# A change to a kernel

A Trainium2 kernel in raw Bass for eight cores. Each change is traced through the code before it is run; then its result is given, and at the end why.

## The inputs

From the reference program:

~~~python
kernel_name = 'mk_seq_postln_d1_jaxref_1024_d87385'
def setup_inputs(seed: int = 0):
    np.random.seed(seed)
    _w = jnp.asarray
    def _L0_attn_setup():
        import jax, jax.numpy as jnp
        import numpy as np
        SEQ_LEN = 2048
        DIM_EMB = 1024
        DIM_K = 1024
        DIM_V = 1024
        BATCH = 4
        key = jax.random.key(seed)
        kx, kq, kk, kv, ko = jax.random.split(key, 5)
        s = DIM_EMB ** (-0.5)
        return {'x': jax.random.normal(kx, (BATCH, SEQ_LEN, DIM_EMB), dtype=jnp.float32), 'Wq': jax.random.normal(kq, (DIM_EMB, DIM_K), dtype=jnp.float32) * s, 'Wk': jax.random.normal(kk, (DIM_EMB, DIM_K), dtype=jnp.float32) * s, 'Wv': jax.random.normal(kv, (DIM_EMB, DIM_V), dtype=jnp.float32) * s, 'Wo': jax.random.normal(ko, (DIM_V, DIM_V), dtype=jnp.float32) * DIM_V ** (-0.5)}
    _L0_attn_in = _L0_attn_setup()
    def _L0_ffn_setup():
        import jax, jax.numpy as jnp
        import numpy as np
        DIM = 1024
        HIDDEN = 3072
        SCALE = 1.0 / 127.0
        def _dequant(w_int, dtype):
            return w_int.astype(dtype) * jnp.asarray(SCALE, dtype)
        key = jax.random.key(seed)
        k_x, k_g, k_u, k_d = jax.random.split(key, 4)
        x = jax.random.normal(k_x, (4, 2048, DIM), dtype=jnp.float32)
        w_gate = jax.random.randint(k_g, (HIDDEN, DIM), -127, 128, dtype=jnp.int32)
        w_up = jax.random.randint(k_u, (HIDDEN, DIM), -127, 128, dtype=jnp.int32)
        w_down = jax.random.randint(k_d, (DIM, HIDDEN), -127, 128, dtype=jnp.int32)
        return {'x': x, 'w_gate': w_gate, 'w_up': w_up, 'w_down': w_down}
    _L0_ffn_in = _L0_ffn_setup()
    _d = {
        "L0_attn_x": _L0_attn_in["x"],
        "L0_attn_Wq": _L0_attn_in["Wq"],
        "L0_attn_Wk": _L0_attn_in["Wk"],
        "L0_attn_Wv": _L0_attn_in["Wv"],
        "L0_attn_Wo": _L0_attn_in["Wo"],
        "L0_ffn_w_gate": _L0_ffn_in["w_gate"],
        "L0_ffn_w_up": _L0_ffn_in["w_up"],
        "L0_ffn_w_down": _L0_ffn_in["w_down"],
    }
    _x0 = _d["L0_attn_x"]
    _d["L0_attn_x"] = jax.random.normal(jax.random.fold_in(jax.random.key(seed), 1), (16, 2048, 1024), dtype=_x0.dtype)
    del _x0
    return _d
~~~

## The kernel

This version passes the check below. Parts that the changes do not touch are left out, as marked.

~~~python
import numpy as np
import concourse.bass as bass
import concourse.mybir as mybir
from concourse.bass_utils import run_bass_kernel_spmd
F32 = mybir.dt.float32
BF16 = mybir.dt.bfloat16
I32 = mybir.dt.int32
AF = mybir.ActivationFunctionType
ALU = mybir.AluOpType
AX = mybir.AxisListType
P = 128
S = 2048
D = 1024
H = 3072
NT = S // P
ND = D // P
NH = H // P
NG = NT // 4
SEQ_PER_CORE = 2
N_CORES = 8
NU = SEQ_PER_CORE * NT
NB = SEQ_PER_CORE * NG
INV_SQRT_DK = 1.0 / 32.0
DEQ = 1.0 / 127.0
EPS = 1e-5
KB = 1024
NXR = 3
NXT = 6
NV = 18
NE = 3
LAG = 2
NTP = 4
NHP = NH // 2
NBLK = NU // 2
ITS = ([(hp, tp) for tp0 in (0, 2) for hp in (0, 1) for tp in (tp0, tp0 + 1)]
       + [(hp, tp) for hp in range(2, NHP) for tp in range(NTP)])
NIT = len(ITS)
G_MM = 14
G_DVE = 12
G_ACT = 6
D_MM = 7
D_DVE = 8
LEAD = 10
def q_index(G, m):
    return m if G == 0 else step_index(4 * (G - 1) + m // 2) + m % 2
def step_index(u):
    return 8 + 4 * min(u, NU - 4) + 2 * max(u - (NU - 4), 0)
def v_index(u, h):
    return step_index(u) + (2 if u < NU - 4 else 0) + h
def build_program():
    nc = bass.Bass("TRN2", target_bir_lowering=False)
    x_d = nc.dram_tensor("x", [SEQ_PER_CORE, S, D], F32, kind="ExternalInput")
    xt_d = nc.dram_tensor("xt", [SEQ_PER_CORE, NG, P, ND, 512], F32, kind="ExternalInput")
    wqt_d = nc.dram_tensor("wqt", [2, 4, P, 2, 512], F32, kind="ExternalInput")
    wkt_d = nc.dram_tensor("wkt", [2, 4, P, 2, 512], F32, kind="ExternalInput")
    wvt_d = nc.dram_tensor("wvt", [2, 4, P, 2, 512], F32, kind="ExternalInput")
    wo_d = nc.dram_tensor("wo", [2, 4, P, 2, 512], F32, kind="ExternalInput")
    wgu_d = nc.dram_tensor("wgu", [NH, P, 2, ND, P], I32, kind="ExternalInput")
    wdt_d = nc.dram_tensor("wdt", [12, P, 4, 512], I32, kind="ExternalInput")
    out_d = nc.dram_tensor("out", [SEQ_PER_CORE, S, D], F32, kind="ExternalOutput")
    y_dram = nc.dram_tensor("ydram", [SEQ_PER_CORE * S, D], F32, kind="Internal")
    ybf_dram = nc.dram_tensor("ybf", [SEQ_PER_CORE * S, D], BF16, kind="Internal")
    wdx_dram = nc.dram_tensor("wdx", [12, P, 7, 512], BF16, kind="Internal")
    h_dram = nc.dram_tensor("hdram", [NBLK, P, NH, 256], BF16, kind="Internal")
    PS = nc.alloc_psum_tensor("PS", [P, 4096], F32)
    avail = nc.sbuf_bytes_remaining - 1024
    backing = nc.alloc_sbuf_tensor("backing", [P, avail], mybir.dt.uint8)
    base = nc.lookup_mloc(backing).addr
    def at(name, off, shape, dtype):
        return nc.alloc_sbuf_tensor_at(name, list(shape), dtype, offset=base + off)
    def bank(k, width=512):
        return PS[:, k * 512:k * 512 + width]
    identb = at("identb", 0, [P, P], BF16)
# ... lines 74 to 76 left out
    ri = at("ri", 576, [P, 4], F32)
    mhalf = at("mhalf", 608, [P, 1], F32)
    stats = at("stats", 640, [P, 2, 2, 6], F32)
    mv = at("mv", 736, [P, 2, 2], F32)
    ve = at("ve", 768, [P, 2], F32)
    rstd = at("rstd", 800, [P, 2], F32)
    shift = at("shift", 832, [P, 2], F32)
    xr = [at(f"xr{i}", 2 * KB + 4 * KB * i, [P, D], F32) for i in range(NXR)]
    R = 14 * KB
    A = at("A", R, [P, ND, D], BF16)
    B = at("B", R + 16 * KB, [P, ND, D], BF16)
    wq = [at(f"wq{i}", R + 32 * KB + 8 * KB * i, [P, ND, 512], BF16) for i in range(2)]
    wk = [at(f"wk{i}", R + 130 * KB + 8 * KB * i, [P, ND, 512], BF16) for i in range(2)]
    wv = [at(f"wv{i}", R + 96 * KB + 8 * KB * i, [P, ND, 512], BF16) for i in range(2)]
    wo = [at(f"wo{i}", R + 112 * KB + 8 * KB * i, [P, ND, 512], BF16) for i in range(2)]
    xT = [at(f"xT{i}", R + 48 * KB + 8 * KB * i, [P, ND, 512], BF16) for i in range(NXT)]
    qT = [at(f"qT{i}", R + 32 * KB + 8 * KB * i, [P, ND, 512], BF16) for i in range(2)]
    V = [at(f"v{i}", R + (96 + 2 * i) * KB, [P, D], BF16) for i in range(NV)]
    E = [at(f"E{i}", o * KB, [P, S], BF16) for i, o in enumerate((146, 150, 154))]
    ET = [at(f"ET{i}", o * KB, [P, NT, P], BF16) for i, o in enumerate((158, 162, 166))]
    WA = [at(f"wa{i}", (14 + 14 * i) * KB, [P, 2, ND, P], BF16) for i in range(2)]
    WB = [at(f"wb{i}", (18 + 14 * i) * KB, [P, 2, ND, P], BF16) for i in range(2)]
    WS = [[at(f"ws{i}{j}", (22 + 14 * i + 2 * j) * KB, [P, 2, 4, P], BF16) for j in range(3)] for i in range(2)]
    ra = [at(f"ra{i}", o * KB, [P, ND, 512], BF16) for i, o in enumerate((170, 78, 198, 94))]
    rb = [at(f"rb{i}", o * KB, [P, ND, 512], BF16) for i, o in enumerate((178, 86, 102, 122))]
    ys = [[at(f"ys{i}{j}", o * KB, [P, 4, 512], BF16) for j, o in enumerate(of)]
          for i, of in enumerate(((186, 190, 194), (46, 50, 138), (110, 114, 118), (130, 134, 142)))]
    tmp = [at(f"tmp{i}", o * KB, [P, 512], F32) for i, o in enumerate([42, 44, 158, 160, *range(54, 70, 2)])]
    Tg, Cg, Tu, Cu, s12, s21 = [tmp[2 * i:2 * i + 2] for i in range(6)]
    wst = at("wst", 70 * KB, [P, 7, 512], BF16)
    hst = [at(f"hst{i}", o * KB, [P, 4, 2, 256], BF16) for i, o in enumerate((146, 154, 166))]
    def wd_comp(name, of):
        return [at(f"{name}{i}", o * KB, [P, 4, 512], BF16) for i, o in enumerate(of)]
    wd12 = wd_comp("wd12", (14, 18, 22))
    wd21 = wd_comp("wd21", (150, 162, 170))
    wds0 = wd_comp("wds0", (174, 178, 182))
    wd22 = wd_comp("wd22", (186, 190, 194))
    wd11 = wd_comp("wd11", (46, 50, 78))
    wds21 = wd_comp("wds21", (82, 86, 90))
    wds12 = wd_comp("wds12", (138, 102, 106))
    wd_all = (wd12, wd21, wds0, wd22, wd11, wds21, wds12)
    wd_place = (1, 2, 6, 3, 0, 5, 4)
    hb = [at(f"hb{i}", o * KB, [P, NH, 256], BF16) for i, o in enumerate((110, 122, 54))]
    hs = [[at(f"hs{i}{j}", o * KB, [P, 12, P], BF16) for j, o in enumerate(of)]
          for i, of in enumerate(((198, 201, 10), (134, 142, 146), (66, 69, 72)))]
    dT = [at(f"dT{i}", (42 + 2 * i) * KB, [P, 512], F32) for i in range(2)]
    xd = [at(f"xd{i}", o * KB, [P, D], F32) for i, o in enumerate((2, 6, 28, 32))]
    def sem(name):
        return nc.alloc_semaphore(name=name)
    wq_in = [[sem(f"wq_in{a}{i}") for i in range(4)] for a in range(2)]
    wk_in = [[sem(f"wk_in{a}{i}") for i in range(4)] for a in range(2)]
    wv_in = [[sem(f"wv_in{a}{i}") for i in range(4)] for a in range(2)]
    wo_in = [[sem(f"wo_in{a}{i}") for i in range(4)] for a in range(2)]
    xt_in = [sem(f"xt_in{i}") for i in range(NXT)]
    w_in = [sem(f"w_in{i}") for i in range(2)]
    wd_in = [sem(f"wd_in{i}") for i in range(7)]
    wst_in = sem("wst_in")
    wst_out = sem("wst_out")
    xr_in = [sem(f"xr_in{i}") for i in range(NXR)]
    yt_in = [sem(f"yt_in{i}") for i in range(NTP)]
    xd_in = [sem(f"xd_in{i}") for i in range(4)]
    hb_in = [sem(f"hb_in{i}") for i in range(3)]
# ... lines 139 to 147 left out
    pe_gu = sem("pe_gu")
    pe_dn = sem("pe_dn")
    act_wp = sem("act_wp")
    act_proj = sem("act_proj")
    act_exp = sem("act_exp")
    act_g = sem("act_g")
    act_d = sem("act_d")
    act_nrm = sem("act_nrm")
    dve_wp = sem("dve_wp")
    dve_nmax = sem("dve_nmax")
    dve_ri = sem("dve_ri")
    dve_res = sem("dve_res")
    dve_d = sem("dve_d")
    dve_st = sem("dve_st")
    dve_mv = sem("dve_mv")
    dve_nrm = sem("dve_nrm")
    dve_g = sem("dve_g")
    dve_w = sem("dve_w")
    dve_ws = sem("dve_ws")
    dve_yc = sem("dve_yc")
    dve_hs = sem("dve_hs")
    pool_const = sem("pool_const")
    pool_w = sem("pool_w")
    pool_yc = sem("pool_yc")
    pool_shift = sem("pool_shift")
    pool_ve = sem("pool_ve")
    pool_rstd = sem("pool_rstd")
    def y_stores(u):
        return 16 * (u // NXR + 1)
    def h_stores(it, sl):
        return 16 * ((it - sl) // 3 + 1)
    def pe_program(e):
        for p in range(2):
            lw, rw = (wq, wk) if p == 0 else (wv, wo)
            l_in, r_in = (wq_in, wk_in) if p == 0 else (wv_in, wo_in)
            for quad in range(4):
                a, b = divmod(quad, 2)
                first = (4 * p + quad) % 2 * 4
                for kc in range(ND):
# ... lines 187 to 189 left out
                    for i in range(4):
                        if kc == 0 and 4 * p + quad >= 2:
                            done = 2 * (4 * p + quad - 2) + i // 2 + 1
                            e.wait_ge(dve_wp if i % 2 else act_wp, done)
                        mm = e.matmul(bank(first + i), lw[a][:, kc, i * P:(i + 1) * P], rw[b][:, kc, :],
                                      start=kc == 0, stop=kc == ND - 1)
# ... lines 196 to 210 left out
        def project_v(u):
            c = (u % 4) * P
            for h in range(2):
                n = v_index(u, h)
                e.wait_ge(act_proj, n - 1)
                for dc in range(ND):
                    mm = e.matmul(bank(4 + (n + 1) % 2), xT[(u // 4) % NXT][:, dc, c:c + P],
                                  B[:, dc, h * 512:(h + 1) * 512], start=dc == 0, stop=dc == ND - 1)
                mm.then_inc(pe_proj, 1)
        def scores(u):
            s, t = divmod(u, NT)
            g, j = divmod(t, 4)
            q = qT[(u // 4) % 2]
            e.wait_ge(act_proj, q_index(u // 4, ND - 1) + 1)
            if u == 0:
                e.wait_ge(pool_const, 2)
            else:
                e.wait_ge(act_exp, u)
            for c in range(g + 1):
                w = 512 if c < g else (j + 1) * P
                for dc in range(ND):
                    mm = e.matmul(bank(c, w), q[:, dc, j * P:(j + 1) * P], xT[(4 * s + c) % NXT][:, dc, 0:w],
                                  start=dc == 0, stop=dc == ND - 1)
                    if c == g and dc == 0:
                        e.matmul(PS[:, c * 512 + j * P:c * 512 + (j + 1) * P], identb[:], maskb[:],
                                 start=False, stop=False)
            mm.then_inc(pe_sc, 1)
        def attend(u):
            s, t = divmod(u, NT)
            e.wait_ge(et_in[u % NE], 16 * (u // NE + 1))
            e.wait_ge(act_proj, v_index(u, 1) + 1)
            if u > 0:
                e.wait_ge(dve_res, u)
            for h in range(2):
                for k in range(t + 1):
                    mm = e.matmul(bank(6 + h), ET[u % NE][:, k, :], V[(s * NT + k) % NV][:, h * 512:(h + 1) * 512],
                                  start=k == 0, stop=k == t)
            mm.then_inc(pe_att, 1)
        for m in range(ND):
            project_q(0, m)
        for u in range(NU):
            if u // 4 + 1 < NB:
# ... lines 253 to 256 left out
            if u >= LAG:
                attend(u - LAG)
        for u in range(NU - LAG, NU):
            attend(u)
        def gate_up(it):
            hp, tp = ITS[it]
            b = hp % 2
            bk = [bank((6 * it + j) % 8) for j in range(6)]
            gp, gq, up, uq, gr, ur = bk
            M = it * G_DVE
            def product(out, w, y, start):
                for dc in range(4):
                    mm = e.matmul(out, w[:, dc, :], y[:, dc, :], start=start and dc == 0, stop=dc == 3,
                                  skip_group_check=not start)
                mm.then_inc(pe_gu, 1)
            def w_ready(n):
                if tp == 0 and hp < 2:
                    e.wait_ge(pool_w, 5 * hp + n)
                elif tp == 0:
                    e.wait_ge(dve_w, 5 * (hp - 2) + n)
            if tp == 0:
                e.wait_ge(w_in[b], 32 * (hp // 2 + 1))
            if hp == 0:
                if tp < 2:
                    e.wait_ge(dve_yc, tp + 1)
                else:
                    e.wait_ge(pool_yc, tp - 1)
            if it == 0:
                e.wait_ge(act_exp, NU)
                e.wait_ge(act_proj, v_index(NU - 1, 1) + 1)
            if it == 1:
                e.wait_ge(dve_res, NU)
            if it >= 2:
                e.wait_ge(dve_g, M - 2 * G_DVE + 10)
# ... lines 291 to 294 left out
            if it >= 1:
                e.wait_ge(dve_g, M - G_DVE + 7)
            product(up, WA[b][:, 1, 0:4], rb[tp][:, 0:4], True)
            if it >= 1:
                e.wait_ge(dve_g, M - G_DVE + 8)
            product(uq, WB[b][:, 1, 4:8], ra[tp][:, 4:8], True)
            if it >= 1:
                e.wait_ge(dve_g, M - G_DVE + 9)
            w_ready(1)
            product(gr, WS[b][0][:, 0], ys[tp][0], True)
            if it >= 1:
                e.wait_ge(dve_g, M - G_DVE + 11)
            product(ur, WS[b][0][:, 1], ys[tp][0], True)
# ... lines 308 to 327 left out
        def down(blk):
            p, q, r = [bank(3 * (blk % 2) + j) for j in range(3)]
            h, (h0, h1, h2) = hb[blk % 3], hs[blk % 3]
            M = blk * D_DVE
            def product(out, a, w, start):
                for hc in range(12):
                    if blk == 0 and hc % 4 == 0:
                        e.wait_ge(wd_in[wd_all.index(w)], 16 * (hc // 4 + 1))
                    mm = e.matmul(out, a[:, hc, :], w[hc // 4][:, hc % 4, :],
                                  start=start and hc == 0, stop=hc == 11,
                                  skip_group_check=not start)
                mm.then_inc(pe_dn, 1)
            e.wait_ge(hb_in[blk % 3], 16 * (blk // 3 + 1))
            if blk == 0:
                e.wait_ge(dve_g, (NIT - 2) * G_DVE + 10)
            elif blk == 1:
                e.wait_ge(dve_g, (NIT - 1) * G_DVE + 11)
            else:
                e.wait_ge(dve_d, M - 2 * D_DVE + 7)
            product(p, h[:, 0:12, 0:P], wd12, True)
            if blk == 0:
                e.wait_ge(dve_g, (NIT - 2) * G_DVE + 12)
            elif blk >= 2:
                e.wait_ge(dve_d, M - 2 * D_DVE + 8)
            product(q, h[:, 12:24, P:256], wd21, True)
            if blk == 0:
                e.wait_ge(dve_g, (NIT - 1) * G_DVE + 7)
            e.wait_ge(dve_hs, 5 * blk + 1)
            product(r, h0, wds0, True)
            e.wait_ge(act_d, blk + 1)
            e.wait_ge(dve_hs, 5 * blk + 2)
            product(p, h1, wd22, False)
            e.wait_ge(dve_d, M + 1)
            e.wait_ge(dve_hs, 5 * blk + 3)
            product(q, h2, wd11, False)
            e.wait_ge(dve_d, M + 5)
            e.wait_ge(dve_hs, 5 * blk + 4)
            product(p, h[:, 12:24, 0:P], wds21, False)
            e.wait_ge(dve_d, M + 6)
            e.wait_ge(dve_hs, 5 * blk + 5)
            product(q, h[:, 0:12, P:256], wds12, False)
        for it in range(NIT):
# ... lines 370 to 372 left out
    def act_program(e):
# ... lines 374 to 382 left out
        def evict(n, dst):
            e.wait_ge(pe_proj, n + 1)
            e.copy(dst, bank(4 + (n + 1) % 2)).then_inc(act_proj, 1)
        for m in range(ND):
            evict(q_index(0, m), qT[0][:, m, :])
        for u in range(NU):
            G = u // 4 + 1
# ... lines 390 to 401 left out
        for it in range(NIT):
            k = it % 2
            gp, gq, up, uq, gr, ur = [bank((6 * it + j) % 8) for j in range(6)]
            M = it * G_MM
            e.wait_ge(pe_gu, M + 1)
            e.copy(Tg[k][:], gp).then_inc(act_g, 1)
            e.wait_ge(pe_gu, M + 3)
            if it >= 2:
                e.wait_ge(dve_g, (it - 1) * G_DVE)
            e.copy(Tu[k][:], up).then_inc(act_g, 1)
            e.wait_ge(pe_gu, M + 7)
            e.activation(s12[k][:], gp, AF.Silu, scale=DEQ).then_inc(act_g, 1)
            e.wait_ge(pe_gu, M + 8)
            e.activation(s21[k][:], gq, AF.Silu, scale=DEQ).then_inc(act_g, 1)
            e.wait_ge(dve_g, it * G_DVE + 7)
            e.activation(gr, Cg[k][:], AF.Silu, scale=DEQ).then_inc(act_g, 1)
            e.wait_ge(dve_g, it * G_DVE + 8)
            e.activation(ur, Tg[k][:], AF.Silu, scale=DEQ).then_inc(act_g, 1)
        for blk in range(NBLK):
            e.wait_ge(pe_dn, blk * D_MM + 1)
            if blk >= 2:
                e.wait_ge(dve_d, (blk - 2) * D_DVE + 4)
            e.copy(dT[blk % 2][:], bank(3 * (blk % 2))).then_inc(act_d, 1)
            for v in (2 * blk, 2 * blk + 1):
                r = xd[v % 4]
                e.wait_ge(pool_shift, v + 1)
                e.activation(r[:], r[:], AF.Identity, bias=shift[:, v % 2:v % 2 + 1],
                             scale=rstd[:, v % 2:v % 2 + 1]).then_inc(act_nrm, 1)
    def dve_program(e):
        for p in range(2):
            dst = A if p == 0 else B
            for quad in range(4):
                a, b = divmod(quad, 2)
                for i in (1, 3):
                    k = 4 * (4 * p + quad) + i
                    e.wait_ge(pe_wp, k + 1)
                    e.tensor_scalar_mul(dst[:, a * 4 + i, b * 512:(b + 1) * 512], bank(k % 8),
                                        INV_SQRT_DK if p == 0 else 1.0).then_inc(dve_wp, 1)
        def row_stats(r, sl, h):
            return e.bn_stats(stats[:, sl, h, :], r[:, h * 512:(h + 1) * 512])
        def normalise(r, L):
            sl = L % 2
            e.wait_ge(dve_st, L + 1)
            if L >= 2:
                e.wait_ge(pool_ve, L - 1)
            e.bn_aggr(mv[:, sl, :], stats[:, sl, :, :].rearrange("p a c -> p (a c)")).then_inc(dve_mv, 1)
            e.wait_ge(pool_rstd, L + 1)
            e.tensor_scalar(r[:], r[:], mv[:, sl, 0:1], rstd[:, sl:sl + 1],
                            ALU.subtract, ALU.mult).then_inc(dve_nrm, 1)
        def attended(u):
            r = xr[u % NXR]
            q4 = u % 4
            e.wait_ge(act_exp, u + 1)
            e.reciprocal(ri[:, q4:q4 + 1], rs[:, q4:q4 + 1]).then_inc(dve_ri, 1)
            e.wait_ge(pe_att, u + 1)
            e.wait_ge(dve_ri, u + 1)
            e.wait_ge(xr_in[u % NXR], 16 * (u // NXR + 1))
            e.scalar_tensor_tensor(r[:], PS[:, 3072:4096], ri[:, q4:q4 + 1], r[:],
                                   ALU.mult, ALU.add).then_inc(dve_res, 1)
            e.wait_ge(dve_res, u + 1)
            row_stats(r, u % 2, 0)
            row_stats(r, u % 2, 1).then_inc(dve_st, 1)
            normalise(r, u)
        def y_sum(tp, op):
# ... lines 466 to 491 left out
        def gate_up(it):
            k = it % 2
            gp, gq, up, uq, gr, ur = [bank((6 * it + j) % 8) for j in range(6)]
            M = it * G_MM
            A0 = it * G_ACT
            M0 = it * G_DVE
            h = hst[it % 3]
            def two(ap):
                return ap.rearrange("p (a b) -> p a b", a=2)
            e.wait_ge(pe_gu, M + 2)
            e.wait_ge(act_g, A0 + 1)
            e.tensor_tensor(Tg[k][:], gq, Tg[k][:], ALU.add).then_inc(dve_g, 1)
            e.wait_ge(pe_gu, M + 4)
            e.wait_ge(act_g, A0 + 2)
            e.tensor_tensor(Tu[k][:], uq, Tu[k][:], ALU.add).then_inc(dve_g, 1)
            e.wait_ge(pe_gu, M + 5)
            e.wait_ge(dve_g, M0 + 1)
            e.tensor_tensor(Tg[k][:], gr, Tg[k][:], ALU.add).then_inc(dve_g, 1)
            e.wait_ge(pe_gu, M + 6)
            e.wait_ge(dve_g, M0 + 2)
            e.tensor_tensor(Tu[k][:], ur, Tu[k][:], ALU.add).then_inc(dve_g, 1)
            e.wait_ge(pe_gu, M + 9)
            e.wait_ge(act_g, A0 + 3)
            if it >= 3:
                e.wait_ge(h_out[it % 3], h_stores(it - 3, it % 3))
            e.tensor_tensor(h[:, 2:4, 0, :], two(up), two(s12[k][:]), ALU.mult).then_inc(dve_g, 1)
            e.wait_ge(pe_gu, M + 10)
            e.wait_ge(act_g, A0 + 4)
            e.tensor_tensor(h[:, 0:2, 1, :], two(uq), two(s21[k][:]), ALU.mult).then_inc(dve_g, 1)
            e.wait_ge(pe_gu, M + 11)
            e.wait_ge(dve_g, M0 + 3)
            e.tensor_tensor(Cg[k][:], Tg[k][:], gp, ALU.subtract).then_inc(dve_g, 1)
            e.wait_ge(pe_gu, M + 12)
            e.tensor_tensor(Tg[k][:], Tg[k][:], gq, ALU.subtract).then_inc(dve_g, 1)
            e.wait_ge(pe_gu, M + 13)
            e.wait_ge(dve_g, M0 + 4)
            e.tensor_tensor(Cu[k][:], Tu[k][:], up, ALU.subtract).then_inc(dve_g, 1)
            e.wait_ge(dve_g, M0 + 9)
            e.wait_ge(act_g, A0 + 5)
            e.tensor_tensor(h[:, 0:2, 0, :], two(Cu[k][:]), two(gr), ALU.mult).then_inc(dve_g, 1)
            e.wait_ge(pe_gu, M + 14)
            e.tensor_tensor(Tu[k][:], Tu[k][:], uq, ALU.subtract).then_inc(dve_g, 1)
            e.wait_ge(dve_g, M0 + 11)
            e.wait_ge(act_g, A0 + 6)
            e.tensor_tensor(h[:, 2:4, 1, :], two(Tu[k][:]), two(ur), ALU.mult).then_inc(dve_g, 1)
        def w_sum(hp, op):
            b = hp % 2
            a11, a12 = WA[b][:, :, 0:4, :], WA[b][:, :, 4:8, :]
            a21, a22 = WB[b][:, :, 0:4, :], WB[b][:, :, 4:8, :]
            if op == 0:
                e.wait_ge(w_in[b], 32 * (hp // 2 + 1))
                e.tensor_tensor(WS[b][0][:], a11, a22, ALU.add).then_inc(dve_w, 1)
            elif op == 1:
                e.tensor_tensor(WS[b][2][:], a11, a12, ALU.add).then_inc(dve_w, 1)
            elif op == 2:
                e.tensor_tensor(WS[b][1][:], a21, a22, ALU.add).then_inc(dve_w, 1)
            elif op == 3:
                e.tensor_tensor(a12, a22, a12, ALU.subtract).then_inc(dve_w, 1)
            else:
                e.tensor_tensor(a21, a11, a21, ALU.subtract).then_inc(dve_w, 1)
        def wd_sums(n):
            e.wait_ge(wst_in, 16 * (n + 1))
            e.tensor_tensor(wst[:, 4, :], wst[:, 0, :], wst[:, 1, :], ALU.add)
            e.tensor_tensor(wst[:, 5, :], wst[:, 2, :], wst[:, 3, :], ALU.add)
            e.tensor_tensor(wst[:, 6, :], wst[:, 0, :], wst[:, 3, :], ALU.add)
            e.tensor_tensor(wst[:, 1, :], wst[:, 1, :], wst[:, 3, :], ALU.subtract)
            e.tensor_tensor(wst[:, 2, :], wst[:, 2, :], wst[:, 0, :], ALU.subtract).then_inc(dve_ws, 1)
        for it in range(NIT):
            gate_up(it)
            hp, tp = divmod(it, NTP)
            if 1 <= hp <= NHP - 2 and tp >= 1:
                for op in ((0, 1), (2, 3), (4,))[tp - 1]:
                    w_sum(hp + 1, op)
            if 1 <= hp <= 6 and tp in (1, 3):
                wd_sums(2 * hp - 2 + tp // 2)
        def h_sums(blk, ops):
            h, (h0, h1, h2) = hb[blk % 3], hs[blk % 3]
            a11, a21, a12, a22 = h[:, 0:12, 0:P], h[:, 0:12, P:256], h[:, 12:24, 0:P], h[:, 12:24, P:256]
            for op in ops:
                if op == 0:
                    e.wait_ge(hb_in[blk % 3], 16 * (blk // 3 + 1))
                    if blk >= 3:
                        e.wait_ge(pe_dn, (blk - 3) * D_MM + 5)
                    e.tensor_tensor(h0[:], a11, a22, ALU.add).then_inc(dve_hs, 1)
                elif op == 1:
                    e.tensor_tensor(h1[:], a11, a12, ALU.add).then_inc(dve_hs, 1)
                elif op == 2:
                    e.tensor_tensor(h2[:], a21, a22, ALU.add).then_inc(dve_hs, 1)
                elif op == 3:
                    e.tensor_tensor(a12, a22, a12, ALU.subtract).then_inc(dve_hs, 1)
                else:
                    e.tensor_tensor(a21, a11, a21, ALU.subtract).then_inc(dve_hs, 1)
        def down(blk):
            p, q, r = [bank(3 * (blk % 2) + j) for j in range(3)]
            T = dT[blk % 2]
            K = DEQ * DEQ
            va, vb = 2 * blk, 2 * blk + 1
            xa, xb = xd[va % 4], xd[vb % 4]
            lo, hi = slice(0, 512), slice(512, 1024)
            M = blk * D_MM
            M0 = blk * D_DVE
            e.wait_ge(pe_dn, M + 2)
            e.wait_ge(act_d, blk + 1)
            e.tensor_tensor(T[:], q, T[:], ALU.add).then_inc(dve_d, 1)
            if blk + 1 < NBLK:
                h_sums(blk + 1, (0, 1))
            e.wait_ge(pe_dn, M + 3)
            e.wait_ge(dve_d, M0 + 1)
            e.tensor_tensor(T[:], r, T[:], ALU.add).then_inc(dve_d, 1)
            e.wait_ge(dve_d, M0 + 2)
            e.wait_ge(xd_in[va % 4], 16 * (va // 4 + 1))
            e.scalar_tensor_tensor(xa[:, lo], T[:], K, xa[:, lo], ALU.mult, ALU.add).then_inc(dve_d, 1)
            e.wait_ge(xd_in[vb % 4], 16 * (vb // 4 + 1))
            e.scalar_tensor_tensor(xb[:, hi], T[:], K, xb[:, hi], ALU.mult, ALU.add).then_inc(dve_d, 1)
            e.wait_ge(pe_dn, M + 4)
            e.scalar_tensor_tensor(xa[:, hi], p, K, xa[:, hi], ALU.mult, ALU.add).then_inc(dve_d, 1)
            e.wait_ge(pe_dn, M + 5)
            e.scalar_tensor_tensor(xb[:, lo], q, K, xb[:, lo], ALU.mult, ALU.add).then_inc(dve_d, 1)
            e.wait_ge(dve_d, M0 + 6)
            row_stats(xa, va % 2, 1)
            row_stats(xb, vb % 2, 0)
            e.wait_ge(pe_dn, M + 6)
            e.scalar_tensor_tensor(xa[:, lo], p, -K, xa[:, lo], ALU.mult, ALU.add).then_inc(dve_d, 1)
            e.wait_ge(dve_d, M0 + 7)
            row_stats(xa, va % 2, 0).then_inc(dve_st, 1)
            aggregate(va)
            e.wait_ge(pe_dn, M + 7)
            e.scalar_tensor_tensor(xb[:, hi], q, -K, xb[:, hi], ALU.mult, ALU.add).then_inc(dve_d, 1)
            e.wait_ge(dve_d, M0 + 8)
            row_stats(xb, vb % 2, 1).then_inc(dve_st, 1)
            aggregate(vb)
            if blk + 1 < NBLK:
                h_sums(blk + 1, (2, 3, 4))
        def aggregate(v):
            sl = v % 2
            e.wait_ge(dve_st, NU + v + 1)
            if v >= 2:
                e.wait_ge(pool_shift, v - 1)
            e.bn_aggr(mv[:, sl, :], stats[:, sl, :, :].rearrange("p a c -> p (a c)")).then_inc(dve_mv, 1)
        h_sums(0, range(5))
        for blk in range(NBLK):
            down(blk)
    def pool_program(e):
        def load_half(w, src, done, a):
            for i in range(4):
                e.dma_start(out=w[a][:, 2 * i:2 * i + 2, :], in_=src.ap()[a, i]).then_inc(done[a][i], 16)
# ... lines 638 to 643 left out
        load_half(wo, wo_d, wo_in, 0)
        load_half(wo, wo_d, wo_in, 1)
        load_half(wv, wvt_d, wv_in, 1)
        def load_xt(G):
            e.dma_start(out=xT[G % NXT][:], in_=xt_d.ap()[G // NG, G % NG]).then_inc(xt_in[G % NXT], 16)
        def load_w(hp):
            b = hp % 2
            e.dma_start(out=WA[b][:], in_=wgu_d.ap()[2 * hp]).then_inc(w_in[b], 16)
            e.dma_start(out=WB[b][:], in_=wgu_d.ap()[2 * hp + 1]).then_inc(w_in[b], 16)
        def w_sum(hp, op):
            b = hp % 2
            a11, a12 = WA[b][:, :, 0:4, :], WA[b][:, :, 4:8, :]
            a21, a22 = WB[b][:, :, 0:4, :], WB[b][:, :, 4:8, :]
            if op == 0:
                e.wait_ge(w_in[b], 32 * (hp // 2 + 1))
                e.tensor_tensor(WS[b][0][:], a11, a22, ALU.add).then_inc(pool_w, 1)
            elif op == 1:
                e.tensor_tensor(WS[b][2][:], a11, a12, ALU.add).then_inc(pool_w, 1)
            elif op == 2:
                e.tensor_tensor(WS[b][1][:], a21, a22, ALU.add).then_inc(pool_w, 1)
            elif op == 3:
                e.tensor_tensor(a12, a22, a12, ALU.subtract).then_inc(pool_w, 1)
            else:
                e.tensor_tensor(a21, a11, a21, ALU.subtract).then_inc(pool_w, 1)
        def y_sums(tp):
            a, b, (t0, t1, t2) = ra[tp], rb[tp], ys[tp]
            e.wait_ge(yt_in[tp], 128)
            e.tensor_tensor(t2[:], a[:, 4:8, :], b[:, 4:8, :], ALU.add)
            e.tensor_tensor(t0[:], a[:, 0:4, :], b[:, 4:8, :], ALU.add)
            e.tensor_tensor(t1[:], a[:, 0:4, :], b[:, 0:4, :], ALU.add)
            e.tensor_tensor(a[:, 4:8, :], a[:, 4:8, :], a[:, 0:4, :], ALU.subtract)
            e.tensor_tensor(b[:, 0:4, :], b[:, 0:4, :], b[:, 4:8, :], ALU.subtract).then_inc(pool_yc, 1)
        def load_wst(n):
            if n >= 1:
                e.wait_ge(wst_out, 16 * n)
            e.dma_start(out=wst[:, 0:4, :], in_=wdt_d.ap()[n]).then_inc(wst_in, 16)
            e.wait_ge(dve_ws, n + 1)
            e.dma_start(out=wdx_dram.ap()[n], in_=wst[:]).then_inc(wst_out, 16)
        for G in range(NG):
            load_xt(G)
        e.memset(mhalf[:], -0.5)
        e.memset(identb[:], 0.0)
        e.memset(maskb[:], 0.0).then_inc(pool_const, 1)
        e.wait_ge(pool_const, 1)
        e.affine_select(out=identb[:], in_=identb[:], compare_op=ALU.not_equal, fill=1.0, base=0,
                        pattern=[[-1, P]], channel_multiplier=1)
        e.affine_select(out=maskb[:], in_=maskb[:], compare_op=ALU.is_ge, fill=-1e30, base=0,
                        pattern=[[-1, P]], channel_multiplier=1).then_inc(pool_const, 1)
        def norm_scale(L):
            sl = L % 2
            e.wait_ge(dve_mv, L + 1)
            if L >= 2:
                e.wait_ge(dve_nrm, L - 1)
            e.tensor_scalar_add(ve[:, sl:sl + 1], mv[:, sl, 1:2], EPS).then_inc(pool_ve, 1)
            e.wait_ge(pool_ve, L + 1)
            e.tensor_tensor(rstd[:, sl:sl + 1], ve[:, sl:sl + 1], mhalf[:], ALU.pow).then_inc(pool_rstd, 1)
        def attended(u):
            norm_scale(u)
            e.wait_ge(dve_nrm, u + 1)
            e.dma_start(out=ybf_dram.ap()[u * P:(u + 1) * P, :], in_=xr[u % NXR][:]).then_inc(yb_out[u % NXR], 16)
        for u in range(NU):
            if u in (4, 6):
                load_xt(u // 2 + 2)
            if u in (NT, NT + 2):
                e.wait_ge(pe_sc, NT)
                load_xt(6 + (u - NT) // 2)
            if u == NU - 4:
# ... lines 711 to 714 left out
            if u >= NU - 3:
                for op in ((0, 1), (2, 3), (4,))[u - (NU - 3)]:
                    w_sum(0, op)
        e.wait_ge(pe_proj, v_index(NU - 1, 1) + 1)
        load_w(1)
        for u in range(NU - LAG, NU):
            attended(u)
        for op in range(5):
            w_sum(1, op)
        e.wait_ge(pe_att, NU)
        y_sums(2)
        y_sums(3)
        for hp in range(2, NHP):
            last = max(it for it in range(NIT) if ITS[it][0] == hp - 2)
            e.wait_ge(pe_gu, (last + 1) * G_MM)
            load_w(hp)
            if hp < 8:
                load_wst(2 * hp - 4)
                load_wst(2 * hp - 3)
        def norm_shift(v):
            sl = v % 2
            e.wait_ge(dve_mv, NU + v + 1)
            if v >= 2:
                e.wait_ge(act_nrm, v - 1)
            else:
                e.wait_ge(dve_nrm, NU)
            e.tensor_scalar_add(ve[:, sl:sl + 1], mv[:, sl, 1:2], EPS).then_inc(pool_ve, 1)
            e.wait_ge(pool_ve, NU + v + 1)
            e.tensor_tensor(rstd[:, sl:sl + 1], ve[:, sl:sl + 1], mhalf[:], ALU.pow).then_inc(pool_rstd, 1)
            e.wait_ge(pool_rstd, NU + v + 1)
            e.tensor_scalar(shift[:, sl:sl + 1], mv[:, sl, 0:1], rstd[:, sl:sl + 1], -1.0,
                            ALU.mult, ALU.mult).then_inc(pool_shift, 1)
        for v in range(NU):
            norm_shift(v)
    def sp_program(e):
        def load_x(u):
            if u >= NXR:
                e.wait_ge(y_out[u % NXR], y_stores(u - NXR))
                e.wait_ge(yb_out[u % NXR], y_stores(u - NXR))
            e.dma_start(out=xr[u % NXR][:], in_=x_d.ap()[u // NT, (u % NT) * P:(u % NT + 1) * P, :]
                        ).then_inc(xr_in[u % NXR], 16)
        def y_piece(r):
            tp, i = divmod(r, 8)
            dst = (rb if i >= 4 else ra)[tp]
            e.wait_ge(yb_out[r % NXR], y_stores(r))
            e.dma_start_transpose(dst[:, :, (i % 4) * P:(i % 4 + 1) * P],
                                  ybf_dram.ap()[r * P:(r + 1) * P, :]).then_inc(yt_in[tp], 16)
        def transpose(u):
            es = u % NE
            e.wait_ge(act_exp, u + 1)
            if u >= NE:
                e.wait_ge(pe_att, u - NE + 1)
            t = u % NT
            e.dma_start_transpose(ET[es][:, 0:t + 1, :], E[es][:, 0:(t + 1) * P]).then_inc(et_in[es], 16)
        def store_y(u):
            e.wait_ge(dve_nrm, u + 1)
            e.dma_start(out=y_dram.ap()[u * P:(u + 1) * P, :], in_=xr[u % NXR][:]).then_inc(y_out[u % NXR], 16)
# ... lines 772 to 788 left out
        def store_h(it):
            hp, tp = ITS[it]
            e.wait_ge(dve_g, (it + 1) * G_DVE)
            e.dma_start(out=h_dram.ap()[4 * tp:4 * tp + 4, :, 2 * hp:2 * hp + 2, :]
                        .rearrange("b p c t -> p b (c t)"),
                        in_=hst[it % 3][:].rearrange("p b c t -> p b (c t)")).then_inc(h_out[it % 3], 16)
        def load_h(blk):
            for sl in range(3):
                e.wait_ge(h_out[sl], h_stores(NIT - NTP + blk // 4, sl))
            if blk >= 3:
                e.wait_ge(pe_dn, (blk - 2) * D_MM)
            e.dma_start(out=hb[blk % 3][:], in_=h_dram.ap()[blk]).then_inc(hb_in[blk % 3], 16)
        def load_wd(k):
            c, n = divmod(k, 3)
            e.wait_ge(wst_out, 16 * 12)
            e.dma_start(out=wd_all[c][n][:], in_=wdx_dram.ap()[4 * n:4 * n + 4, :, wd_place[c], :]
                        .rearrange("h p d -> p h d")).then_inc(wd_in[c], 16)
        def load_y(v):
            if v < 4:
                for sl in range(NXR):
                    e.wait_ge(y_out[sl], y_stores(max(u for u in range(NU) if u % NXR == sl)))
                    e.wait_ge(yb_out[sl], y_stores(max(u for u in range(NU) if u % NXR == sl)))
            else:
                e.wait_ge(o_out[v % 4], 16 * (v // 4))
            e.dma_start(out=xd[v % 4][:], in_=y_dram.ap()[v * P:(v + 1) * P, :]).then_inc(xd_in[v % 4], 16)
        def store_out(v):
            e.wait_ge(act_nrm, v + 1)
            e.dma_start(out=out_d.ap()[v // NT, (v % NT) * P:(v % NT + 1) * P, :],
                        in_=xd[v % 4][:]).then_inc(o_out[v % 4], 16)
        for it in range(NIT):
            store_h(it)
            if it == NIT - 8:
                load_y(0)
                load_y(1)
            if it >= NIT - 5 and it < NIT - 1:
                e.wait_ge(pe_gu, (it + 1) * G_MM)
                for k in range(*((0, 5), (5, 12), (12, 19), (19, 21))[it - (NIT - 5)]):
                    load_wd(k)
            if it == NIT - 2:
                load_h(0)
        load_h(1)
        load_h(2)
        load_y(2)
        load_y(3)
        for blk in range(NBLK):
            store_out(2 * blk)
            store_out(2 * blk + 1)
# ... lines 836 to 840 left out
        for sl in range(4):
            e.wait_ge(o_out[sl], 16 * (NU // 4))
    with nc.Block() as block:
        block.tensor(pe_program)
# ... lines 845 to 849 left out
def halves(w):
    return np.ascontiguousarray(w.reshape(4, 2, P, 2, 512).transpose(3, 0, 2, 1, 4))
# ... lines 852 to 875 left out
~~~

## The check

Each version is built for the chip and then run in the instruction-level simulator with its race detector on. The run must end, and the outputs must be finite and agree with the reference within bounds. A version can fail by a data race, a semaphore race, a deadlock, NaN or inf, wrong values, a read of memory that it has not written, or a refusal by the build. The simulator fills memory that was never written with NaN and refuses most reads of bytes that still belong to an earlier tile. The race detector takes semaphore waits and drains, with what follows from them, as order. Queue order serves between TensorE's matmuls and transposes, except in the row-tile case below; on another engine it does not order a compute instruction's write after an earlier compute instruction's read, whatever the distance. It also counts as data races, when nothing orders them, two engines on one PSUM bank and 32-partition quadrant, reads included; two matmuls from different row tiles of one tiling mode into one bank and quadrant; and two Pool instructions in which different Q7 cores both read or both write the same 16 partitions, the cores being counted from each operand's start partition. A wait on an engine's compute instruction covers its earlier compute instructions. Most reads of SBUF or PSUM bytes last written under another tensor's name are refused, padding included.

## Change 1, to the kernel above

~~~diff
--- before.py
+++ after.py
@@ -81,6 +81,8 @@
     ve = at("ve", 768, [P, 2], F32)
     rstd = at("rstd", 800, [P, 2], F32)
     shift = at("shift", 832, [P, 2], F32)
+    std = at("std", 864, [P, 2], F32)
+    epsb = at("epsb", 896, [P, 1], F32)
     xr = [at(f"xr{i}", 2 * KB + 4 * KB * i, [P, D], F32) for i in range(NXR)]
     R = 14 * KB
     A = at("A", R, [P, ND, D], BF16)
@@ -94,9 +96,10 @@
     V = [at(f"v{i}", R + (96 + 2 * i) * KB, [P, D], BF16) for i in range(NV)]
     E = [at(f"E{i}", o * KB, [P, S], BF16) for i, o in enumerate((146, 150, 154))]
     ET = [at(f"ET{i}", o * KB, [P, NT, P], BF16) for i, o in enumerate((158, 162, 166))]
-    WA = [at(f"wa{i}", (14 + 14 * i) * KB, [P, 2, ND, P], BF16) for i in range(2)]
-    WB = [at(f"wb{i}", (18 + 14 * i) * KB, [P, 2, ND, P], BF16) for i in range(2)]
-    WS = [[at(f"ws{i}{j}", (22 + 14 * i + 2 * j) * KB, [P, 2, 4, P], BF16) for j in range(3)] for i in range(2)]
+    WA = [at(f"wa{i}", o * KB, [P, 2, ND, P], BF16) for i, o in enumerate((14, 28, 150))]
+    WB = [at(f"wb{i}", o * KB, [P, 2, ND, P], BF16) for i, o in enumerate((18, 32, 162))]
+    WS = [[at(f"ws{i}{j}", (o + 2 * j) * KB, [P, 2, 4, P], BF16) for j in range(3)]
+          for i, o in enumerate((22, 36, 70))]
     ra = [at(f"ra{i}", o * KB, [P, ND, 512], BF16) for i, o in enumerate((170, 78, 198, 94))]
     rb = [at(f"rb{i}", o * KB, [P, ND, 512], BF16) for i, o in enumerate((178, 86, 102, 122))]
     ys = [[at(f"ys{i}{j}", o * KB, [P, 4, 512], BF16) for j, o in enumerate(of)]
@@ -107,18 +110,18 @@
     hst = [at(f"hst{i}", o * KB, [P, 4, 2, 256], BF16) for i, o in enumerate((146, 154, 166))]
     def wd_comp(name, of):
         return [at(f"{name}{i}", o * KB, [P, 4, 512], BF16) for i, o in enumerate(of)]
-    wd12 = wd_comp("wd12", (14, 18, 22))
-    wd21 = wd_comp("wd21", (150, 162, 170))
-    wds0 = wd_comp("wds0", (174, 178, 182))
-    wd22 = wd_comp("wd22", (186, 190, 194))
-    wd11 = wd_comp("wd11", (46, 50, 78))
-    wds21 = wd_comp("wds21", (82, 86, 90))
-    wds12 = wd_comp("wds12", (138, 102, 106))
+    wd12 = wd_comp("wd12", (150, 162, 70))
+    wd21 = wd_comp("wd21", (74, 14, 18))
+    wds0 = wd_comp("wds0", (22, 182, 186))
+    wd22 = wd_comp("wd22", (190, 194, 78))
+    wd11 = wd_comp("wd11", (82, 86, 90))
+    wds21 = wd_comp("wds21", (46, 50, 138))
+    wds12 = wd_comp("wds12", (198, 202, 102))
     wd_all = (wd12, wd21, wds0, wd22, wd11, wds21, wds12)
     wd_place = (1, 2, 6, 3, 0, 5, 4)
-    hb = [at(f"hb{i}", o * KB, [P, NH, 256], BF16) for i, o in enumerate((110, 122, 54))]
+    hb = [at(f"hb{i}", o * KB, [P, NH, 256], BF16) for i, o in enumerate((170, 110, 54))]
     hs = [[at(f"hs{i}{j}", o * KB, [P, 12, P], BF16) for j, o in enumerate(of)]
-          for i, of in enumerate(((198, 201, 10), (134, 142, 146), (66, 69, 72)))]
+          for i, of in enumerate(((10, 106, 122), (134, 142, 146), (66, 125, 128)))]
     dT = [at(f"dT{i}", (42 + 2 * i) * KB, [P, 512], F32) for i in range(2)]
     xd = [at(f"xd{i}", o * KB, [P, D], F32) for i, o in enumerate((2, 6, 28, 32))]
     def sem(name):
@@ -128,7 +131,7 @@
     wv_in = [[sem(f"wv_in{a}{i}") for i in range(4)] for a in range(2)]
     wo_in = [[sem(f"wo_in{a}{i}") for i in range(4)] for a in range(2)]
     xt_in = [sem(f"xt_in{i}") for i in range(NXT)]
-    w_in = [sem(f"w_in{i}") for i in range(2)]
+    w_in = [sem(f"w_in{i}") for i in range(3)]
     wd_in = [sem(f"wd_in{i}") for i in range(7)]
     wst_in = sem("wst_in")
     wst_out = sem("wst_out")
@@ -153,6 +156,7 @@
     act_g = sem("act_g")
     act_d = sem("act_d")
     act_nrm = sem("act_nrm")
+    act_std = sem("act_std")
     dve_wp = sem("dve_wp")
     dve_nmax = sem("dve_nmax")
     dve_ri = sem("dve_ri")
@@ -169,9 +173,14 @@
     pool_const = sem("pool_const")
     pool_w = sem("pool_w")
     pool_yc = sem("pool_yc")
-    pool_shift = sem("pool_shift")
+    dve_rstd = sem("dve_rstd")
+    dve_shift = sem("dve_shift")
     pool_ve = sem("pool_ve")
     pool_rstd = sem("pool_rstd")
+    def w_buf(hp):
+        return 2 if hp == 2 else hp % 2
+    def w_loads(hp):
+        return 32 * (1 if hp <= 2 else (hp + 1) // 2 if hp % 2 else hp // 2)
     def y_stores(u):
         return 16 * (u // NXR + 1)
     def h_stores(it, sl):
@@ -239,11 +248,14 @@
             s, t = divmod(u, NT)
             e.wait_ge(et_in[u % NE], 16 * (u // NE + 1))
             e.wait_ge(act_proj, v_index(u, 1) + 1)
-            if u > 0:
+            if u == NU - 1:
+                e.wait_ge(dve_res, NU - 2)
+            elif 0 < u < NU - 2:
                 e.wait_ge(dve_res, u)
+            b0 = 4 if u == NU - 2 else 6
             for h in range(2):
                 for k in range(t + 1):
-                    mm = e.matmul(bank(6 + h), ET[u % NE][:, k, :], V[(s * NT + k) % NV][:, h * 512:(h + 1) * 512],
+                    mm = e.matmul(bank(b0 + h), ET[u % NE][:, k, :], V[(s * NT + k) % NV][:, h * 512:(h + 1) * 512],
                                   start=k == 0, stop=k == t)
             mm.then_inc(pe_att, 1)
         for m in range(ND):
@@ -260,7 +272,7 @@
             attend(u)
         def gate_up(it):
             hp, tp = ITS[it]
-            b = hp % 2
+            b = w_buf(hp)
             bk = [bank((6 * it + j) % 8) for j in range(6)]
             gp, gq, up, uq, gr, ur = bk
             M = it * G_DVE
@@ -275,7 +287,7 @@
                 elif tp == 0:
                     e.wait_ge(dve_w, 5 * (hp - 2) + n)
             if tp == 0:
-                e.wait_ge(w_in[b], 32 * (hp // 2 + 1))
+                e.wait_ge(w_in[b], w_loads(hp))
             if hp == 0:
                 if tp < 2:
                     e.wait_ge(dve_yc, tp + 1)
@@ -298,6 +310,8 @@
             if it >= 1:
                 e.wait_ge(dve_g, M - G_DVE + 8)
             product(uq, WB[b][:, 1, 4:8], ra[tp][:, 4:8], True)
+            if it == 0:
+                e.wait_ge(dve_res, NU - 1)
             if it >= 1:
                 e.wait_ge(dve_g, M - G_DVE + 9)
             w_ready(1)
@@ -424,7 +438,10 @@
             e.copy(dT[blk % 2][:], bank(3 * (blk % 2))).then_inc(act_d, 1)
             for v in (2 * blk, 2 * blk + 1):
                 r = xd[v % 4]
-                e.wait_ge(pool_shift, v + 1)
+                e.wait_ge(dve_mv, NU + v + 1)
+                e.activation(std[:, v % 2:v % 2 + 1], mv[:, v % 2, 1:2], AF.Sqrt, bias=epsb[:],
+                             scale=1.0).then_inc(act_std, 1)
+                e.wait_ge(dve_shift, v + 1)
                 e.activation(r[:], r[:], AF.Identity, bias=shift[:, v % 2:v % 2 + 1],
                              scale=rstd[:, v % 2:v % 2 + 1]).then_inc(act_nrm, 1)
     def dve_program(e):
@@ -456,7 +473,8 @@
             e.wait_ge(pe_att, u + 1)
             e.wait_ge(dve_ri, u + 1)
             e.wait_ge(xr_in[u % NXR], 16 * (u // NXR + 1))
-            e.scalar_tensor_tensor(r[:], PS[:, 3072:4096], ri[:, q4:q4 + 1], r[:],
+            pv = PS[:, 2048:3072] if u == NU - 2 else PS[:, 3072:4096]
+            e.scalar_tensor_tensor(r[:], pv, ri[:, q4:q4 + 1], r[:],
                                    ALU.mult, ALU.add).then_inc(dve_res, 1)
             e.wait_ge(dve_res, u + 1)
             row_stats(r, u % 2, 0)
@@ -535,11 +553,11 @@
             e.wait_ge(act_g, A0 + 6)
             e.tensor_tensor(h[:, 2:4, 1, :], two(Tu[k][:]), two(ur), ALU.mult).then_inc(dve_g, 1)
         def w_sum(hp, op):
-            b = hp % 2
+            b = w_buf(hp)
             a11, a12 = WA[b][:, :, 0:4, :], WA[b][:, :, 4:8, :]
             a21, a22 = WB[b][:, :, 0:4, :], WB[b][:, :, 4:8, :]
             if op == 0:
-                e.wait_ge(w_in[b], 32 * (hp // 2 + 1))
+                e.wait_ge(w_in[b], w_loads(hp))
                 e.tensor_tensor(WS[b][0][:], a11, a22, ALU.add).then_inc(dve_w, 1)
             elif op == 1:
                 e.tensor_tensor(WS[b][2][:], a11, a12, ALU.add).then_inc(dve_w, 1)
@@ -562,8 +580,8 @@
             if 1 <= hp <= NHP - 2 and tp >= 1:
                 for op in ((0, 1), (2, 3), (4,))[tp - 1]:
                     w_sum(hp + 1, op)
-            if 1 <= hp <= 6 and tp in (1, 3):
-                wd_sums(2 * hp - 2 + tp // 2)
+            if 3 <= hp <= 8 and tp in (1, 3):
+                wd_sums(2 * hp - 6 + tp // 2)
         def h_sums(blk, ops):
             h, (h0, h1, h2) = hb[blk % 3], hs[blk % 3]
             a11, a21, a12, a22 = h[:, 0:12, 0:P], h[:, 0:12, P:256], h[:, 12:24, 0:P], h[:, 12:24, P:256]
@@ -626,8 +644,13 @@
             sl = v % 2
             e.wait_ge(dve_st, NU + v + 1)
             if v >= 2:
-                e.wait_ge(pool_shift, v - 1)
+                e.wait_ge(act_nrm, v - 1)
             e.bn_aggr(mv[:, sl, :], stats[:, sl, :, :].rearrange("p a c -> p (a c)")).then_inc(dve_mv, 1)
+            e.wait_ge(act_std, v + 1)
+            e.reciprocal(rstd[:, sl:sl + 1], std[:, sl:sl + 1]).then_inc(dve_rstd, 1)
+            e.wait_ge(dve_rstd, v + 1)
+            e.tensor_scalar(shift[:, sl:sl + 1], mv[:, sl, 0:1], rstd[:, sl:sl + 1], -1.0,
+                            ALU.mult, ALU.mult).then_inc(dve_shift, 1)
         h_sums(0, range(5))
         for blk in range(NBLK):
             down(blk)
@@ -647,15 +670,15 @@
         def load_xt(G):
             e.dma_start(out=xT[G % NXT][:], in_=xt_d.ap()[G // NG, G % NG]).then_inc(xt_in[G % NXT], 16)
         def load_w(hp):
-            b = hp % 2
+            b = w_buf(hp)
             e.dma_start(out=WA[b][:], in_=wgu_d.ap()[2 * hp]).then_inc(w_in[b], 16)
             e.dma_start(out=WB[b][:], in_=wgu_d.ap()[2 * hp + 1]).then_inc(w_in[b], 16)
         def w_sum(hp, op):
-            b = hp % 2
+            b = w_buf(hp)
             a11, a12 = WA[b][:, :, 0:4, :], WA[b][:, :, 4:8, :]
             a21, a22 = WB[b][:, :, 0:4, :], WB[b][:, :, 4:8, :]
             if op == 0:
-                e.wait_ge(w_in[b], 32 * (hp // 2 + 1))
+                e.wait_ge(w_in[b], w_loads(hp))
                 e.tensor_tensor(WS[b][0][:], a11, a22, ALU.add).then_inc(pool_w, 1)
             elif op == 1:
                 e.tensor_tensor(WS[b][2][:], a11, a12, ALU.add).then_inc(pool_w, 1)
@@ -682,6 +705,7 @@
         for G in range(NG):
             load_xt(G)
         e.memset(mhalf[:], -0.5)
+        e.memset(epsb[:], EPS)
         e.memset(identb[:], 0.0)
         e.memset(maskb[:], 0.0).then_inc(pool_const, 1)
         e.wait_ge(pool_const, 1)
@@ -722,30 +746,16 @@
         for op in range(5):
             w_sum(1, op)
         e.wait_ge(pe_att, NU)
+        load_w(2)
         y_sums(2)
         y_sums(3)
-        for hp in range(2, NHP):
+        for hp in range(3, NHP):
             last = max(it for it in range(NIT) if ITS[it][0] == hp - 2)
             e.wait_ge(pe_gu, (last + 1) * G_MM)
             load_w(hp)
-            if hp < 8:
-                load_wst(2 * hp - 4)
-                load_wst(2 * hp - 3)
-        def norm_shift(v):
-            sl = v % 2
-            e.wait_ge(dve_mv, NU + v + 1)
-            if v >= 2:
-                e.wait_ge(act_nrm, v - 1)
-            else:
-                e.wait_ge(dve_nrm, NU)
-            e.tensor_scalar_add(ve[:, sl:sl + 1], mv[:, sl, 1:2], EPS).then_inc(pool_ve, 1)
-            e.wait_ge(pool_ve, NU + v + 1)
-            e.tensor_tensor(rstd[:, sl:sl + 1], ve[:, sl:sl + 1], mhalf[:], ALU.pow).then_inc(pool_rstd, 1)
-            e.wait_ge(pool_rstd, NU + v + 1)
-            e.tensor_scalar(shift[:, sl:sl + 1], mv[:, sl, 0:1], rstd[:, sl:sl + 1], -1.0,
-                            ALU.mult, ALU.mult).then_inc(pool_shift, 1)
-        for v in range(NU):
-            norm_shift(v)
+            if 4 <= hp < 10:
+                load_wst(2 * hp - 8)
+                load_wst(2 * hp - 7)
     def sp_program(e):
         def load_x(u):
             if u >= NXR:
@@ -820,13 +830,26 @@
             if it == NIT - 8:
                 load_y(0)
                 load_y(1)
-            if it >= NIT - 5 and it < NIT - 1:
-                e.wait_ge(pe_gu, (it + 1) * G_MM)
-                for k in range(*((0, 5), (5, 12), (12, 19), (19, 21))[it - (NIT - 5)]):
+                for k in range(4):
+                    load_wd(k)
+            if it == NIT - 5:
+                e.wait_ge(pe_gu, (NIT - 4) * G_MM)
+                for k in range(4, 7):
+                    load_wd(k)
+            if it == NIT - 4:
+                e.wait_ge(pe_gu, (NIT - 3) * G_MM)
+                for k in range(7, 11):
+                    load_wd(k)
+                load_h(0)
+            if it == NIT - 3:
+                e.wait_ge(pe_gu, (NIT - 2) * G_MM)
+                for k in range(11, 18):
                     load_wd(k)
             if it == NIT - 2:
-                load_h(0)
-        load_h(1)
+                e.wait_ge(pe_gu, (NIT - 1) * G_MM)
+                for k in range(18, 21):
+                    load_wd(k)
+                load_h(1)
         load_h(2)
         load_y(2)
         load_y(3)
~~~

### Trace

1. The hunks in order.
 - `std` at bytes 864 to 872 and `epsb` at 896 to 900 are added.
 - `WA`, `WB` and `WS` get a third buffer at 150, 162 and 70 KB.
 - The `wd*`, `hb` and `hs` offsets move.
 - `w_in` grows to three; `act_std`, `dve_rstd` and `dve_shift` replace `pool_shift`; `w_buf` and `w_loads` are new.
 - `attend(30)` moves from banks 6 and 7 to banks 4 and 5, and its `dve_res` waits change. `gate_up(0)` gains a wait on `dve_res`. DVE's `attended` reads the new banks.
 - `wd_sums` and `load_wst` move two values of `hp` later.
 - The final normalisation leaves Pool for ACT (Sqrt) and DVE (reciprocal, shift).
 - SP spreads `load_wd` and `load_h` over earlier iterations.

2. Do the weight buffer counts agree? `w_in[0]` is incremented for hp 0, 4, 6, 8 and 10. `w_loads` gives 32, 64, 96, 128, 160. `w_in[1]` serves hp 1, 3, 5, ... with 32, 64, 96, .... `w_in[2]` serves hp=2 only, at 32. All match.

3. Is the third weight buffer free when it is written? WA[2] (150 to 154 KB) is E[1], and WB[2] (162 to 166) is ET[1]. Pool issues `load_w(2)` after `e.wait_ge(pe_att, NU)`. Every attend has then read its ET, and each attend waited on `et_in`, so the transposes have read E. WS[2] (70 to 76) overlies xT[1]. DVE writes it after iterations 5 and 6, when all scores are long finished. Closed.

4. wst (70 to 77) overlies WS[2]. The first `load_wst(0)` runs at hp=4, after `pe_gu` reached 12*14. Iteration 11 is the last of hp=2, so WS[2] is dead. DVE calls `wd_sums(0)` and `wd_sums(1)` at iterations 13 and 15, where 2*3-6=0. The last sums are 10 and 11 at iterations 33 and 35, and Pool's last pair is at hp=9: 10 and 11. Pool asks for nothing that DVE can only give later, so there is no cycle.

5. SP's loads at the end, with NIT=48.
 - At it=40, k 0 to 3 go to 150, 162, 70 and 74 KB. hp=2 is over, and `wst_out` 192 precedes the writes over wst.
 - At it=43, k 4 to 6 go to 14, 18 and 22. hp=10, the last user of buffer 0, ended at it=43, and `pe_gu` 44*14 is awaited.
 - At it=44, k 7 to 10 go to 182 to 198 and hb[0] to 170 to 182. These are ra[0], rb[0] and ys[0], whose last reader is it=44, with `pe_gu` 45*14 awaited. `store_h(44)` is already issued and `load_h` waits on all three `h_out` counts.
 - At it=45, k 11 to 17 take 78 to 94, 46 to 54 and 138 to 142, which are the tp=1 operands, dead after 46*14.
 - At it=46, k 18 to 20 take 198 to 206 and 102 to 106, and hb[1] takes 110 to 122, the tp=2 operands.
 - hb[2] (54 to 66) comes after `store_h(47)`, so the tmp tiles are dead.
 Closed by the `pe_gu` waits.

6. The new hs pieces are 3 KB each. hs[0] is at 10, 106 and 122. hs[2] is at 66, 125 and 128, ending at 131. wds12 ends at 106 and hs[0][2] ends at 125, so nothing live overlaps. DVE writes them after its last gate_up, which awaited `pe_gu` for iteration 47. No fault.

7. The new normalisation. DVE `bn_aggr(v)` increments `dve_mv`; ACT waits NU+v+1, runs Sqrt into `std`, and increments `act_std`. DVE then runs reciprocal, waits `dve_rstd`, writes shift, and ACT waits `dve_shift` v+1. Could it deadlock? Trip v=0: ACT has passed the dT copy because DVE awaited `act_d` 1. Trip v=2: DVE waits `act_nrm` 1, which ACT reaches after `dve_shift` 1. The last, v=31, waits `act_nrm` 30. No cycle. Reuse of mv, rstd and shift slots is covered by that `act_nrm` wait; reuse of `std` is covered by ACT's wait on the later `dve_mv`. `epsb` is memset before the `pool_const` increments, which PE awaits in `scores(0)` and ACT inherits through PE. The Trainium skill's ScalarE page allows a per-partition bias operand and lists Sqrt as a function. Closed.

8. Banks after attention. `attend(31)` stays in banks 6 and 7 and waits `dve_res` 30, which is DVE's read of u=29 there. `gate_up(0)` writes gr and ur in banks 4 and 5 after `dve_res` 31, DVE's read of u=30. Iteration 1, which uses banks 6 and 7, waits for 32. These reuse orders hold.

9. Are banks 4 and 5 free when `attend(30)` begins? Their other users are the projections: `bank(4 + (n + 1) % 2)`, filled by PE and read by ACT in `evict`. `step_index(30)`=8+4*28+2*2=124, so `v_index(30,1)`=125. `step_index(31)`=126, so V of u=31 has n=126 in bank 5 and n=127 in bank 4. `attend(30)` waits `act_proj` >= 126, which covers evictions up to n=125 only. Evictions 126 and 127 are the ones still reading banks 5 and 4.

10. Does another wait of PE bring those evictions in? The call of `project_v(31)` is in the left-out lines of the u loop, so PE issues it before `attend(30)`, which is in the second loop. `project_v(31, h=1)` waits `act_proj` >= 126, no more. `attend(29)` waits 124 and `dve_res` 29. `scores(31)` waits `act_exp` 31. `attend(30)` also waits `et_in[0]` >= 176, whose last transpose waits `act_exp` 31, that is exp of u=30. The wait on `act_proj` 128 first appears in `attend(31)`, after the writes in question.

11. Can exp of u=30 follow eviction 127 on ACT? That part of act_program is left out. The printed head takes one u at a time with `G = u // 4 + 1`. Nothing printed places V of u=31 ahead of exp 30, and the index order belongs to step u=31. The printed waits then leave `attend(30)`'s first matmul, into bank 4 with start set, unordered with ACT's read of bank 4 for n=127, and likewise bank 5 with n=126. In the old code attention used banks 6 and 7, where `act_proj` mattered only for V's contents; the bank move gives that count a second duty it does not meet.

12. Would elapsed time hide it? `attend(29)` puts 60 matmuls between, so values probably come out right. The detector takes waits as order, and elapsed time is none. PE issue order orders nothing on ACT. The Trainium skill's PSUM page says that a TensorE write and a ScalarE read on one bank and quadrant need a semaphore between them.

13. Weighing. Weights, SP loads and normalisation close on their waits. The one open place is `attend(30)` writing banks 4 and 5 with only `act_proj` 126 awaited while ACT's evictions 126 and 127 read them. The remaining doubt is the unseen ACT order. The forecast is a data race in PSUM.

Verdict before the run: it fails with a data race (chance of passing: 23 in 100).

### Result

The version failed with a data race.

~~~text
PsumBankConflict: PSUM bank conflict (core 0): PE WRITE(PS) and the earlier Activation READ(PS) both use PSUM bank 4, partitions 0-31, and nothing orders them: the earlier instruction is Activation instruction #175 and engine PE is only synchronized with Activation instructions through #173.
Prior Instruction I-8424 : ACT TensorCopy out=[dt.bfloat16@v13_90_set+512:[[1024, 128], [1, 512]]] in=[dt.float32@PS_set+2048:[[4096, 128], [1, 512]]]  update:S[act_proj]++1
Current Instruction I-2991 :  PE Matmult out=[dt.float32@PS_set+2048:[[4096, 128], [1, 512]]] in=[dt.bfloat16@v16_93_set:[[1024, 128], [1, 512]], dt.bfloat16@ET0_98_set:[[2048, 128], [1, 128]]] start_tensor_calc=True stop_tensor_calc=False tile_size=(128, 128) tile_position=(0, 0) 
~~~

## Trying a fix

Steps 9 to 12 found it: Activation #175 writes v13 at +512, so it is eviction n=127 of u=31. PE's Matmult with ET0 and v16 opens attend(30) in bank 4; PE is ordered through #173. That attend must await act_proj 128, for both banks.

~~~diff
--- before.py
+++ after.py
@@ -248,5 +248,5 @@
             s, t = divmod(u, NT)
             e.wait_ge(et_in[u % NE], 16 * (u // NE + 1))
-            e.wait_ge(act_proj, v_index(u, 1) + 1)
+            e.wait_ge(act_proj, v_index(NU - 1 if u == NU - 2 else u, 1) + 1)
             if u == NU - 1:
                 e.wait_ge(dve_res, NU - 2)
~~~

With act_proj at 128 both evictions, n=126 in bank 5 and n=127 in bank 4, precede attend(30). DVE's read follows through pe_att. The new risk is a deadlock, if ACT needed attend(30) before eviction 127; its inputs are project_v(31), issued earlier by PE, and likely exp of u=31, which needs scores(31). The end-phase loads and the new normalisation, hidden until now, close on their printed waits, though left-out lines keep some doubt. Chance of passing: 88 in 100.

The patched version failed with a semaphore race.

~~~text
SemaphoreRace: PE (I-6557) waits for semaphore $145 wd_in4 >= 16, which can be met by SP (I-13202) (incremented it to 16) and also by SP (I-13206) (incremented it to 48): on hardware the wait may pass after either.
~~~

### A second try, on top of the first

The first fault is gone, and another that it hid now shows. wd_in4 is wd_in[4], raised by load_wd k=12, 13 and 14 for wd11. In down(0) PE waits for 16, 32 and 48, but three DMAs in flight, each over several engines, can fill 16 with increments of different pieces, so wd11[0] may not have landed. Before change 1, load_h(0) followed k=19 and 20 on SP, and hb_in[0] brought all the loads in, since a DMA's increment lands after its engine's earlier writes. Change 1 issues load_h(0) at it=44, ahead of k=11 to 20. wd_in[5] and wd_in[6] have the same slip. Each product has to wait once for 48, the semaphore's total; this keeps the early load_h(0), where moving it would undo part of the change.

~~~diff
--- before.py
+++ after.py
@@ -346,6 +346,6 @@
             def product(out, a, w, start):
                 for hc in range(12):
-                    if blk == 0 and hc % 4 == 0:
-                        e.wait_ge(wd_in[wd_all.index(w)], 16 * (hc // 4 + 1))
+                    if blk == 0 and hc == 0:
+                        e.wait_ge(wd_in[wd_all.index(w)], 48)
                     mm = e.matmul(out, a[:, hc, :], w[hc // 4][:, hc % 4, :],
                                   start=start and hc == 0, stop=hc == 11,
~~~

Each of the seven semaphores gets exactly three increments of 16, so no increment stays uncounted at 48, and wd_in[4], wd_in[5] and wd_in[6] close together. SP issues the last loads at it=46 on pe_gu of iteration 46, which PE reaches before down(0), so no cycle arises. The remaining risk is another order that the old place of load_h(0) supplied; store 45's read of hst[0] still precedes load_h(1), and the other printed overlaps close. Chance of passing: 85 in 100.

The patched version passed the check.

The run confirms both orders together: no race is left in attention's banks or at `wd_in`; the patched version was not run on a chip. The patch cures both faults and keeps change 1's loads early. It gives up an overlap: where loads are still in flight, a product of `down(0)` now waits for all three pieces before its first matmul. In the first try, the place of `project_v(31)` and "likely exp of u=31" rest on left-out lines. That try's run tested the `act_proj` wait alone, without passing, and its statement that the end-phase loads close on their printed waits was false.

The second try is wrong that `wd_in[5]` and `wd_in[6]` have the same slip. Before PE waits on either, it waits for `dve_d` at `M + 5`. DVE raises that count after `h_sums(1, (0, 1))`, which waits for `hb_in[1]`, and SP issues `load_h(1)` after k=20. So all six of those loads have landed by then. For `wd_in[3]`, `hb_in[0]` brings in k=9 and 10, and the wait for 48 counts k=11. Only `wd_in[4]` needed the new count, because `dve_d` at `M + 1` comes before `h_sums(1, (0, 1))`; "Each product has to wait once for 48" is therefore stricter than needed.

## Why change 1 failed

The first deciding rule is the check's: two engines on one PSUM bank and quadrant need an order, reads included. Before the change `act_proj` 126 sufficed for `attend(30)`, since attention used banks 6 and 7, guarded by `dve_res`. The Trainium skill's PSUM page says that such an overlap raises an error and spoils the read, so a chip is exposed whenever the two coincide.

The second rule concerns counts. An increment that a wait leaves out is safe when it is ordered after the wait, or after the increments counted; here the later pieces on `wd_in[4]` were ordered after neither. The Trainium skill's DMA page gives the hardware side: with DMAs sharing one semaphore, early completions of a later one can fill the count of an earlier one, so a chip may start on a piece that has not landed.

The trace in hindsight. The forecast named the first fault rightly, and steps 9 and 10 decided it. It missed the second.

Step 5 closes the moved loads "by the `pe_gu` waits". Those free the destinations; they say nothing of PE's counts on `wd_in`. So step 13's "Weights, SP loads and normalisation close on their waits" and its "The one open place" are false, as the second run shows. Moving `load_h(0)` ahead of k=11 called for a recount of every wait that it had covered.

Step 12 is false in "`attend(29)` puts 60 matmuls between": u=29 gives t=13, so 14 times 2, or 28. Its "values probably come out right" is a guess that no run tests. Step 9's "Their other users are the projections" is incomplete, since the weight products (`bank(first + i)`) and `gate_up(0)` also write banks 4 and 5; the verdict does not rest on it.

Step 10 rested on left-out lines for where `project_v(31)` is called, and step 11 for ACT's order. The first run settles step 11's doubt: no unseen wait covers the eviction of n=127.

To carry over. When a matmul group is moved to other PSUM banks, list every engine that still reads or writes those banks and recount whether the existing waits cover the last such access. A wait that was enough for the operand's contents may be too small for the bank's reuse. When a DMA is issued earlier, recount the waits that its completion used to cover: partial counts on a semaphore shared by several DMAs may have been safe only through it.
